# A change to a kernel

A Trainium2 kernel in Tile for eight cores. Each change is traced through the code before it is run; then its result is given, and at the end why.

## The inputs

From the reference program:

~~~python
kernel_name = 'mk_perceiver_d1_seqx_r4_0cb857'
~~~

The reference program's inputs, by name, type and shape, before any split over the cores:

~~~text
x: bfloat16 [128, 32, 256]
ctx_1024: bfloat16 [128, 257, 256]
L0_xattn_Wq: bfloat16 [256, 256]
L0_xattn_Wkv: bfloat16 [256, 512]
L0_attn_Wq: bfloat16 [256, 256]
L0_attn_Wk: bfloat16 [256, 256]
L0_attn_Wv: bfloat16 [256, 256]
L0_ffn_W1: bfloat16 [256, 64]
L0_ffn_b1: bfloat16 [64]
L0_ffn_W2: bfloat16 [64, 8]
L0_ffn_b2: bfloat16 [8]
L0_ffn_Wa: bfloat16 [8, 256, 1024]
L0_ffn_Wb: bfloat16 [8, 1024, 256]
~~~

## The kernel

This version passes the check below. Parts that the changes do not touch are left out, as marked.

~~~python
import math
import concourse.bass as bass
from concourse import mybir
from concourse.kernels.custom_comms.operand import DstId, remote_transfer
from concourse.libnrt import PhysicalAddress, get_dma_mask_from_physical, logical_to_physical_core_id
F32 = mybir.dt.float32
BF = mybir.dt.bfloat16
ACT = mybir.ActivationFunctionType
ALU = mybir.AluOpType
AX = mybir.AxisListType
NB, T, D, KL = 16, 32, 256, 257
NE, DFF = 8, 1024
NSL = 3 * NB
EARLY = 4
SPLIT = 5
GAMMA = 0.96875
ALL = ("core_a", "core_b", "hbm")
def input_shard_spec():
    return {"x": (ALL, None, None), "ctx_1024": (ALL, None, None)}
def kernel(tc, ins, outs):
    nc = tc.nc
    out = outs[0]
    with (
        tc.sbuf_pool(name="const", bufs=1) as cp,
        tc.sbuf_pool(name="main", bufs=1) as mp,
    ):
        ep_cm = tc.sbuf_pool(name="early", bufs=1)
        ep = ep_cm.__enter__()
        def wtile(shape, name):
            return cp.tile(shape, BF, name=name)
        kxd = lambda a: a[:, :].rearrange("(c p) e -> p c e", p=128)
        x_sb = ep.tile([128, 4, D], BF, name="x_sb")
        x_src = ins["x"][:, :, :].rearrange("(tt b) t d -> (b t) tt d", b=4)
        ctxn = ep.tile([128, NB, 2, D], BF, name="ctxn")
        ctxl = ep.tile([4, 4, D], BF, name="ctxl")
# ... lines 36 to 39 left out
        x_tm = ep.tile([128, 4, D], BF, name="x_tm")
        nc.sync.dma_start(out=x_sb[:, 0:2], in_=x_src[:, 0:2])
        nc.scalar.dma_start(out=x_sb[:, 2:4], in_=x_src[:, 2:4])
        nc.sync.dma_start(out=wq_x[:], in_=kxd(ins["L0_xattn_Wq"]))
        nc.scalar.dma_start(out=wkv_x[:, :, 0:D], in_=kxd(ins["L0_xattn_Wkv"])[:, :, 0:D])
        nc.sync.dma_start(out=ctxl[:], in_=ctx[:, 256:257, :].rearrange("(g j) k d -> j g (k d)", j=4))
        for g in range(4):
            for h in range(2):
                bs = slice(4 * g + 2 * h, 4 * g + 2 * h + 2)
                nc.sync.dma_start(out=ctxn[:, bs].rearrange("p b c d -> p b (c d)"), in_=ctx[bs, 0:256, :].rearrange("b (p c) d -> p b (c d)", c=2))
        nc.sync.dma_start(out=wkv_x[:, :, D:2 * D], in_=kxd(ins["L0_xattn_Wkv"])[:, :, D:2 * D])
        nc.sync.dma_start(out=wv_a[:], in_=kxd(ins["L0_attn_Wv"]))
        nc.sync.dma_start(out=x_tm[:], in_=ins["x"][:, :, :].rearrange("b (a q) d -> (b a) q d", a=8))
        nc.sync.dma_start(out=wq_a[:], in_=kxd(ins["L0_attn_Wq"]))
        nc.sync.dma_start(out=wk_a[:], in_=kxd(ins["L0_attn_Wk"]))
        nc.sync.dma_start(out=w1[:], in_=kxd(ins["L0_ffn_W1"]))
        nc.sync.dma_start(out=w2[:], in_=ins["L0_ffn_W2"][:, :])
        nc.sync.dma_start(out=b1[:], in_=ins["L0_ffn_b1"][:].rearrange("(h o) -> h o", o=1))
        nc.sync.dma_start(out=b2[:], in_=ins["L0_ffn_b2"][:].rearrange("(o e) -> o e", o=1))
        wa, wb = [], []
        for e in range(NE):
            wa.append(wtile([128, 2, DFF], f"wa{e}"))
            wb.append(wtile([128, 8, D], f"wb{e}"))
        def load_expert(e):
            return [nc.sync.dma_start(out=wa[e][:], in_=ins["L0_ffn_Wa"][e].rearrange("(c p) f -> p c f", p=128)),
                    nc.sync.dma_start(out=wb[e][:], in_=ins["L0_ffn_Wb"][e].rearrange("(c p) d -> p c d", p=128))]
        for e in range(EARLY):
            load_expert(e)
        PE, SA, DV, PL = (getattr(mybir.EngineType, n) for n in ("PE", "Activation", "DVE", "Pool"))
        man_cm = tc.manual_schedule(engines={PE, SA, DV, PL})
        man_cm.__enter__()
        nc.scalar.preload_act_table_set("exp_and_others")
        zeros = cp.tile([128, 512], BF, name="zeros")
        nc.vector.memset(zeros[:], 0.0)
        identf = cp.tile([128, 128], F32, name="identf")
        nc.gpsimd.memset(identf[:], 0.0)
        nc.gpsimd.affine_select(out=identf[:], in_=identf[:], compare_op=ALU.not_equal, fill=1.0, base=0,
                                pattern=[[-1, 128]], channel_multiplier=1)
        nhalf = cp.tile([128, 4], F32, name="nhalf")
        nc.gpsimd.memset(nhalf[:], -0.5)
        plk = ep.tile([128, 4, 128], BF, name="plk")
        nc.gpsimd.memset(plk[:], 0.0)
        ident = cp.tile([128, 128], BF, name="ident")
        nc.vector.tensor_copy(out=ident[:], in_=identf[:])
        delta = cp.tile([128, T], F32, name="delta")
        nc.vector.tensor_reduce(out=delta[:], in_=identf[:].rearrange("p (j t) -> p t j", t=T), axis=AX.X, op=ALU.add)
        bsel = cp.tile([128, NB], BF, name="bsel")
        t8sel = cp.tile([128, 8], F32, name="t8sel")
        bmask = cp.tile([128, 4], BF, name="bmask")
        with nc.allow_low_precision(reason="0/1 values"):
            nc.vector.tensor_reduce(out=bmask[:], in_=identf[:].rearrange("p (j t) -> p j t", t=T), axis=AX.X, op=ALU.add)
            nc.vector.tensor_reduce(out=bsel[:], in_=identf[:].rearrange("p (b a) -> p b a", b=NB), axis=AX.X, op=ALU.add)
        nc.vector.tensor_reduce(out=t8sel[:], in_=identf[:].rearrange("p (b a) -> p a b", b=NB), axis=AX.X, op=ALU.add)
        def normalise(eng, dst, src, sc_):
            eng.tensor_scalar(out=dst, in0=src, scalar1=sc_[0], scalar2=sc_[1], op0=ALU.subtract, op1=ALU.mult)
        aT = mp.tile([128, 2, 512], BF, name="aT")
        aTt = ep.tile([128, 2, 512], BF, name="aTt")
        xn2 = ep.tile([128, 4, D], BF, name="xn2")
        xn2T = ep.tile([128, 2, 512], BF, name="xn2T")
        dv = mp.tile([128, 4, T], BF, name="dv")
        lp_cm = tc.sbuf_pool(name="ln", bufs=4)
        lp = lp_cm.__enter__()
        psz_cm, psm_cm = tc.psum_pool(name="psZ", bufs=2), tc.psum_pool(name="psM", bufs=2)
        psz, psm = psz_cm.__enter__(), psm_cm.__enter__()
        psx_cm = tc.psum_pool(name="psX", bufs=1)
        psx = psx_cm.__enter__()
        px = [psx.tile([128, 2, D], F32, name=f"px{h}") for h in range(2)]
        ap_cm, psa_cm = tc.sbuf_pool(name="attn", bufs=3), tc.psum_pool(name="psA", bufs=2)
        ap, psa = ap_cm.__enter__(), psa_cm.__enter__()
        def pmm(shape, dt, name):
            return psm.tile(shape, dt, name=name, tag="mm")
        def ppc(shape, dt, name):
            return psa.tile(shape, dt, name=name, tag="pc")
        def dummy(n):
            for i in range(n):
                nc.tensor.matmul(px[i % 2][:].rearrange("p q d -> p (q d)"), lhsT=zeros[:, 0:128], rhs=zeros[:], start=True, stop=True)
        dummy(6)
        st1, mv1, rs1, rp1, rn1 = (lp.tile([128, 4, k], F32, name=f"ln1{i}") for i, k in enumerate((6, 2, 1, 1, 1)))
        nm1 = lp.tile([128, 2], F32, name="nm1")
        xn = ep.tile([128, 4, D], BF, name="xn")
# ... lines 120 to 123 left out
        for g in range(2, 4):
            nc.vector.bn_stats(out=st1[:, g, :], in_=x_sb[:, g, :])
            if g == 2:
                nc.vector.tensor_scalar(out=nm1[:].unsqueeze(2), in0=mv1[:, 0:2, 0:1], scalar1=-1.0, scalar2=None, op0=ALU.mult)
        for g in range(2, 4):
            nc.vector.bn_aggr(out=mv1[:, g, :], in_=st1[:, g, :])
        nc.vector.tensor_scalar(out=rs1[:], in0=mv1[:, :, 1:2], scalar1=1e-5, scalar2=None, op0=ALU.add)
        nc.gpsimd.tensor_tensor(out=rs1[:], in0=rs1[:], in1=nhalf[:].unsqueeze(2), op=ALU.pow)
        nc.gpsimd.tensor_scalar(out=rp1[:], in0=rs1[:], scalar1=1.0 / 16, scalar2=None, op0=ALU.mult)
        nc.gpsimd.tensor_scalar(out=rn1[:], in0=rs1[:], scalar1=-1.0 / 16, scalar2=None, op0=ALU.mult)
        for g in range(2):
            nc.scalar.activation(out=xn[:, g, :], in_=x_sb[:, g, :], func=ACT.Identity, bias=nm1[:, g:g + 1], scale=1.0)
        for g in range(2, 4):
            nc.vector.tensor_scalar(out=xn[:, g, :], in0=x_sb[:, g, :], scalar1=mv1[:, g, 0:1], scalar2=None, op0=ALU.subtract)
        wT = []
        for w, name in ((wq_x, "wqT"), (wkv_x, "wkT")):
            wt = ep.tile([128, 2, D], BF, name=name)
            pt = ppc([128, 2, 2, 128], BF, "pt")
            for ec in range(2):
                for c in range(2):
                    nc.tensor.transpose(pt[:, ec, c, :], w[:, c, 128 * ec:128 * ec + 128], ident[:])
            (nc.scalar.copy if name == "wqT" else nc.vector.tensor_copy)(out=wt[:], in_=pt[:].rearrange("p e c q -> p e (c q)"))
            wT.append(wt)
        dummy(2)
        wqk = ep.tile([128, 2, D], BF, name="wqk")
        pw2 = pmm([128, 2, D], F32, "pw")
        for c in range(2):
            for ec in range(2):
                nc.tensor.matmul(pw2[:, c, :], lhsT=wT[0][:, ec, 128 * c:128 * c + 128], rhs=wT[1][:, ec, :], start=ec == 0, stop=ec == 1)
        nc.scalar.copy(out=wqk[:], in_=pw2[:])
        xnT = ep.tile([128, 2, 512], BF, name="xnT")
        pt = ppc([128, 2, 512], BF, "ptx")
# ... lines 156 to 159 left out
        selrep = cp.tile([128, 16, 128], BF, name="selrep")
        for j in range(4):
            nc.gpsimd.tensor_copy(out=selrep[:, 4 * j:4 * j + 4].rearrange("p q (b a) -> p q b a", a=8),
                                  in_=identf[:, 32 * j:32 * j + 32].rearrange("p (a q) -> p q a", q=4).unsqueeze(2).to_broadcast([128, 4, NB, 8]))
        x2 = mp.tile([128, 4, D], F32, name="x2")
        base = mp.tile([128, 4, D], F32, name="base")
        xn3b = mp.tile([128, 4, D], BF, name="xn3b")
        nreg = mp.tile([1, 4 * NE], mybir.dt.int32, name="nreg")
        s2 = mp.tile([128, 4, 128], BF, name="s2")
        b1f = mp.tile([64, 1], F32, name="b1f")
        p8 = mp.tile([128, NE, 8, NB], BF, name="p8")
        cslot = mp.tile([128, NE], F32, name="cslot")
        lg = mp.tile([128, NE], F32, name="lg")
        msk = mp.tile([128, NE], BF, name="msk")
        mask8 = cp.tile([128, 8, NSL], BF, name="mask8")
        ones16 = cp.tile([128, 128], BF, name="ones16")
        low16 = cp.tile([128, 128], BF, name="low16")
        def constants0():
            nc.gpsimd.tensor_copy(out=mask8[:], in_=t8sel[:].unsqueeze(2).to_broadcast([128, 8, NSL]))
            nc.gpsimd.tensor_copy(out=ones16[:], in_=t8sel[:, 0:1].to_broadcast([128, 128]))
            nc.gpsimd.affine_select(out=low16[:].rearrange("p (b a) -> p b a", a=8), in_=ones16[:].rearrange("p (b a) -> p b a", a=8),
                                    compare_op=ALU.is_gt, fill=0.0, base=0, pattern=[[8, NB], [0, 8]], channel_multiplier=-1)
        iota1 = cp.tile([128, NSL, NE], F32, name="iota1")
        slotpat = cp.tile([128, 8, NB], BF, name="slotpat")
        iota16 = cp.tile([128, 8, NB], F32, name="iota16")
        def constants1():
            nc.gpsimd.iota(iota1[:], pattern=[[1, NSL], [0, NE]], base=1, channel_multiplier=0, allow_small_or_imprecise_dtypes=True)
            nc.gpsimd.iota(iota16[:], pattern=[[0, 8], [1, NB]], base=2, channel_multiplier=0, allow_small_or_imprecise_dtypes=True)
            nc.gpsimd.tensor_tensor(out=iota16[:], in0=iota16[:], in1=mask8[:, :, 0:NB], op=ALU.mult)
            nc.gpsimd.tensor_scalar(out=slotpat[:], in0=iota16[:], scalar1=-1.0, scalar2=None, op0=ALU.add)
        creg = cp.tile([1, 8], mybir.dt.int32, name="creg")
        ntie = cp.tile([128, NE, NE], F32, name="ntie")
        gam = cp.tile([128, T], F32, name="gam")
        ones = cp.tile([128, 128], F32, name="ones")
        one8 = cp.tile([128, NE], F32, name="one8")
        e8 = cp.tile([128, NE], F32, name="e8")
        zT = mp.tile([128, 2, T, 64], BF, name="zT")
        w1f = mp.tile([128, 2, 64], F32, name="w1f")
        w2f = mp.tile([65, NE], F32, name="w2f")
        hr = mp.tile([65, NB, 8], F32, name="hr")
        wp2 = mp.tile([128, 8, 64], F32, name="wp2")
        cm = mp.tile([128, NE], BF, name="cm")
# ... lines 202 to 215 left out
        why = "counts of selected batches: at most 16 each and 48 in all"
        def load(ap, engine, lo, hi):
            _, v = nc.values_load_multi_w_load_instructions(ap, engines=[engine], min_val=lo, max_val=hi,
                                                            skip_runtime_bounds_check_because=why)
            return v
        onesb = cp.tile([128, 128], BF, name="onesb")
        nc.gpsimd.memset(onesb[:], 1.0)
        wvT = ep.tile([128, 2, D], BF, name="wvT")
        wvb0 = ep.tile([128, D], F32, name="wvb0")
        wvb = mp.tile([128, D], F32, name="wvb")
        wvt = mp.tile([128, 1], F32, name="wvt")
# ... lines 227 to 241 left out
        ctxT = ep.tile([128, NB, 2, KL + 1], BF, name="ctxT")
        def last_keys():
            pl_ = pmm([128, 2, NB], BF, "plast")
            for g in range(4):
                for c in range(2):
                    nc.tensor.transpose(pl_[:, c, 4 * g:4 * g + 4], ctxl[:, g, 128 * c:128 * c + 128], ident[0:4, 0:4])
            nc.vector.tensor_copy(out=ctxT[:, :, :, 256], in_=pl_[:].rearrange("p c b -> p b c"))
        def ctx_T(g, jj, engine, pool=ppc):
            pc = pool([128, 2, 2, 256], BF, "pc")
            b0 = 4 * g + 2 * jj
            for j in range(2):
                for c in range(2):
                    for kc in range(2):
                        nc.tensor.transpose(pc[:, j, c, 128 * kc:128 * kc + 128], ctxn[:, b0 + j, kc, 128 * c:128 * c + 128], ident[:])
            (nc.vector.tensor_copy if engine == DV else nc.scalar.copy)(out=ctxT[:, b0:b0 + 2, :, 0:256], in_=pc[:])
        def scores(g):
            sc = scs[g] = psz.tile([128, KL], F32, name="sc", tag="z")
            for c in range(2):
                for j in range(4):
                    nc.tensor.matmul(sc[32 * j:32 * j + 32, :], lhsT=qkT[:, c, 128 * g + 32 * j:128 * g + 32 * j + 32],
                                     rhs=ctxT[:, 4 * g + j, c, 0:KL], start=c == 0, stop=c == 1, tile_position=(0, 32 * j))
        def softmax_a(g):
            nmx = ap.tile([128, 1], F32, name="nmx")
            nc.vector.reduce_max(out=nmx[:], in_=scs[g][:], axis=AX.X)
            nc.vector.tensor_tensor(out=nmx[:], in0=nmx[:], in1=rn1[:, g, :], op=ALU.mult)
            pr = prs[g] = ap.tile([128, KL], BF, name="pr")
            sm = sums[g] = ap.tile([128, 1], F32, name="sm")
            nc.scalar.activation(out=pr[:], in_=scs[g][:], func=ACT.Exp, bias=nmx[:], scale=rp1[:, g, :], accum_out=sm[:])
        def softmax_b(g):
            nc.vector.reciprocal(out=sums[g][:], in_=sums[g][:])
            nc.vector.tensor_scalar(out=prs[g][:], in0=prs[g][:], scalar1=sums[g][:], scalar2=None, op0=ALU.mult)
            nc.vector.tensor_tensor(out=plk[:, g, 0:4], in0=bmask[:], in1=prs[g][:, 256:257].to_broadcast([128, 4]), op=ALU.mult)
        def probs_T(g):
            pp = pmm([128, 3, 128], BF, "pp")
            for kc in range(2):
                nc.tensor.transpose(pp[:, kc, :], prs[g][:, 128 * kc:128 * kc + 128], ident[:])
            nc.tensor.transpose(pp[:, 2, :], plk[:, g, :], ident[:])
            prT = prTs[g] = ap.tile([128, 3, 128], BF, name="prT")
            nc.vector.tensor_copy(out=prT[:], in_=pp[:])
        def attend(g):
            pa = pmm([128, 2, 128], F32, "pa")
            for c in range(2):
                for j in range(4):
                    for kc in range(2):
                        nc.tensor.matmul(pa[:, c, 32 * j:32 * j + 32], lhsT=ctxn[:, 4 * g + j, kc, 128 * c:128 * c + 128],
                                         rhs=prTs[g][:, kc, 32 * j:32 * j + 32], start=c + j + kc == 0, stop=False)
            for c in range(2):
                nc.tensor.matmul(pa[:, c, :], lhsT=ctxl[:, g, 128 * c:128 * c + 128], rhs=prTs[g][0:4, 2, :], start=False, stop=c == 1)
            gs = slice(128 * g, 128 * g + 128)
            nc.scalar.copy(out=aT[:, :, gs], in_=pa[:])
        def reorder(g):
            gs = slice(128 * g, 128 * g + 128)
            nc.gpsimd.tensor_copy(out=aTt[:].rearrange("p c (q x) -> p c q x", q=4)[:, :, :, 32 * g:32 * g + 32],
                                  in_=aT[:, :, gs].rearrange("p c (x q) -> p c q x", q=4))
        ln2 = {}
        def residual(g):
            po = ln2[g] = ppc([128, D], F32, "po") if g < 2 else psz.tile([128, D], F32, name="po", tag="z")
            nc.tensor.matmul(po[:], lhsT=ident[:], rhs=x_sb[:, g, :], start=True, stop=False)
        def project(g):
            po = ln2[g]
            for c in range(2):
                nc.tensor.matmul(po[:], lhsT=aT[:, c, 128 * g:128 * g + 128], rhs=wkv_x[:, c, D:2 * D], start=False, stop=c == 1)
            st, mv, rs, nm, u = (lp.tile([128, k], F32, name=f"ln2{i}") for i, k in enumerate((6, 2, 1, 1, 1)))
            nc.vector.bn_stats(out=st[:], in_=po[:])
            nc.vector.bn_aggr(out=mv[:], in_=st[:])
            nc.vector.tensor_scalar(out=rs[:], in0=mv[:, 1:2], scalar1=1e-5, scalar2=None, op0=ALU.add)
            nc.gpsimd.tensor_tensor(out=rs[:], in0=rs[:], in1=nhalf[:, 0:1], op=ALU.pow)
            ln2[g] = (po, mv[:, 0:1], rs[:], nm[:], u[:])
        def rowsum(g):
            junk = ap.tile([128, D], F32, name="junk")
            nc.vector.tensor_tensor_reduce(out=junk[:], in0=ln2[g][0][:], in1=wvb[:], scale=1.0, scalar=0.0,
                                           op0=ALU.mult, op1=ALU.add, accum_out=ln2[g][4])
        def norm2(g):
            po, mean, rs, nm, u = ln2[g]
            if g < 3:
                nc.gpsimd.tensor_scalar(out=nm, in0=mean, scalar1=rs, scalar2=-1.0, op0=ALU.mult, op1=ALU.mult)
            nc.gpsimd.tensor_scalar(out=dv[:, g, :], in0=delta[:], scalar1=u, scalar2=rs, op0=ALU.mult, op1=ALU.mult)
            if g < 3:
                nc.scalar.activation(out=xn2[:, g, :], in_=po[:], func=ACT.Identity, bias=nm, scale=rs)
            else:
                normalise(nc.vector, xn2[:, g, :], po[:], (mean, rs))
        def xn2_T(g, engine):
            pt = pmm([128, 2, 128], BF, "ptr")
            for c in range(2):
                nc.tensor.transpose(pt[:, c, :], xn2[:, g, 128 * c:128 * c + 128], ident[:])
            dst = xn2T[:].rearrange("p c (q x) -> p c q x", q=4)[:, :, :, 32 * g:32 * g + 32]
            (nc.vector.tensor_copy if engine == DV else nc.scalar.copy)(out=dst, in_=pt[:].rearrange("p c (x q) -> p c q x", q=4))
# ... lines 329 to 331 left out
        qkT = ep.tile([128, 2, 512], BF, name="qkT")
# ... lines 333 to 398 left out
        gmine = mp.tile([128, 2 * T], F32, name="gmine")
        nc.vector.tensor_copy(out=gmine[:], in_=pg[:].rearrange("p c t -> p (c t)"))
        gall = ep.tile([128, 8, 2 * T], F32, name="gall")
        with tc.collective(replica_groups=[list(range(8))], shared_outs=[gall[:]], sems=1) as cc:
            (recv,) = cc.sems
            inc = cc.remote_dma_broadcast_einops(gall[:], gmine[:], remote_sem=recv, repeat="R p f -> S p R f")
            cc.wait_inc(recv, inc, acquire=[gall[:]])
        for e in range(EARLY, NE):
            for dma in load_expert(e):
                tc.add_manual_dep(dma.ins, cc.last_trigger.ins.name,
# ... lines 409 to 411 left out
        for g in range(1, 3):
            xn2_T(g, SA)
        psa_cm.__exit__(None, None, None)
        psb_cm = tc.psum_pool(name="psB", bufs=1)
        ps1 = psb_cm.__enter__()
        constants2()
        nc.gpsimd.tensor_scalar(out=w1f[:], in0=w1[:], scalar1=1.0 / T, scalar2=None, op0=ALU.mult)
        nc.gpsimd.tensor_copy(out=w2f[0:64, :], in_=w2[:])
        nc.gpsimd.tensor_copy(out=w2f[64:65, :], in_=b2[:])
        nc.gpsimd.tensor_copy(out=b1f[:], in_=b1[:])
        xn2_T(3, DV)
        pq2 = [psz.tile([128, 2, D], F32, name="pq2", tag="z") for h in range(2)]
        q2 = ep.tile([128, 4, D], F32, name="q2")
        for q in range(4):
            for c in range(2):
                nc.tensor.matmul(pq2[q // 2][:, q % 2, :], lhsT=xn2T[:, c, 128 * q:128 * q + 128], rhs=wq_a[:, c, :], start=c == 0, stop=c == 1)
            if q % 2:
                nc.scalar.copy(out=q2[:, q - 1:q + 1, :], in_=pq2[q // 2][:])
        for q in range(4):
            for c in range(2):
                nc.tensor.matmul(px[q // 2][:, q % 2, :], lhsT=aTt[:, c, 128 * q:128 * q + 128], rhs=wkv_x[:, c, D:2 * D], start=False, stop=False)
        nc.scalar.preload_act_table_set("gelu_apprx_tanh_and_others")
        if True:
          if True:
            gsum = mp.tile([128, 2, T], BF, name="gsum")
            with nc.allow_low_precision(reason="bf16 matmul operand"):
                nc.vector.tensor_reduce(out=gsum[:].rearrange("p c t -> p (c t)"), in_=gall[:].rearrange("p r f -> p f r"), axis=AX.X, op=ALU.add)
            pm = ps1.tile([128, 2, T], F32, name="pm", tag="pg")
# ... lines 440 to 442 left out
            sTb = mp.tile([128, 2, T], BF, name="sTb")
            with nc.allow_low_precision(reason="bf16 matmul operand"):
                for dc in range(2):
                    nc.vector.tensor_tensor_scan(out=sTb[:, dc, 1:T], data0=gam[:, 1:T], data1=pm[:, dc, 1:T], initial=0.0, op0=ALU.mult, op1=ALU.add)
            nc.vector.tensor_copy(out=sTb[:, :, 0:1], in_=sTb[:, :, 1:2])
            def warm(n):
                for i in range(n):
                    nc.tensor.matmul(pz[i % 2][:], lhsT=zeros[:, 0:128], rhs=zeros[:], start=True, stop=True)
            one_pe, nb_pe, eight_pe, t_pe = load(creg[0:1, 0:4], PE, 1, 512)
            one_sa, nb_sa, _, t_sa, w_sa_, two_sa = load(creg[0:1, 0:6], SA, 1, 512)
            one_dv, nb_dv, _, t_dv = load(creg[0:1, 0:4], DV, 1, 512)
            pS = [pmm([128, 2, T, 8], F32, "pS") for h in range(2)]
            for q in range(4):
                for jj in range(4):
                    nc.tensor.matmul(pS[q // 2][:, q % 2, :, :].rearrange("p t (dc j) -> p j dc t", dc=2)[:, jj], lhsT=selrep[:, 4 * jj + q, :],
                                     rhs=sTb[:], start=True, stop=True)
            st3, mv3, rs3, nm3 = (lp.tile([128, 4, k], F32, name=f"ln3{i}", bufs=1) for i, k in enumerate((6, 2, 1, 1)))
            def product(q):
                pxq = px[q // 2][:, q % 2, :]
                prod = lp.tile([128, D], BF, name="prod")
                nc.vector.tensor_tensor(out=prod[:], in0=q2[:, q, :], in1=pS[q // 2][:, q % 2, :, :].rearrange("p t j -> p (t j)"), op=ALU.mult)
                nc.tensor.matmul(pxq, lhsT=ident[:], rhs=prod[:], start=False, stop=q % 2 == 1)
            def stats(q):
                nc.vector.bn_stats(out=st3[:, q, :], in_=px[q // 2][:, q % 2, :])
            def scale(h):
                qs = slice(2 * h, 2 * h + 2)
                for q in range(2 * h, 2 * h + 2):
                    nc.vector.bn_aggr(out=mv3[:, q, :], in_=st3[:, q, :])
                nc.vector.tensor_scalar(out=rs3[:, qs], in0=mv3[:, qs, 1:2], scalar1=1e-5, scalar2=None, op0=ALU.add)
                nc.gpsimd.tensor_tensor(out=rs3[:, qs], in0=rs3[:, qs], in1=nhalf[:, 0:2].unsqueeze(2), op=ALU.pow)
                nc.vector.tensor_scalar(out=nm3[:, qs], in0=mv3[:, qs, 0:1], scalar1=-1.0, scalar2=None, op0=ALU.mult)
                nc.gpsimd.tensor_tensor(out=nm3[:, qs], in0=nm3[:, qs], in1=rs3[:, qs], op=ALU.mult)
            def norm3(q):
                pxq = px[q // 2][:, q % 2, :]
                if q == 2:
                    normalise(nc.vector, xn3b[:, q, :], pxq, (mv3[:, q, 0:1], rs3[:, q, :]))
                else:
                    nc.scalar.activation(out=xn3b[:, q, :], in_=pxq, func=ACT.Identity, bias=nm3[:, q, :], scale=rs3[:, q, :])
            product(0)
# ... lines 482 to 494 left out
            pz = [psz.tile([128, 512], F32, name=f"pz{c}", tag="z") for c in range(2)]
            pp_ = ps1.tile([128, 2, NB], F32, name="ppool", tag="pg")
# ... lines 497 to 499 left out
            pooled = mp.tile([128, 2, NB], F32, name="pooled")
            nc.vector.tensor_copy(out=pooled[:], in_=pp_[:])
            ph = ps1.tile([64, NB], F32, name="ph", tag="small")
            for c in range(2):
                nc.tensor.matmul(ph[:], lhsT=w1f[:, c, :], rhs=pooled[:, c, :], start=c == 0, stop=c == 1)
            warm(2)
            nc.scalar.activation(out=hr[0:64, :, :], in_=ph[:].unsqueeze(2).to_broadcast([64, NB, 8]), func=ACT.Tanh, bias=b1f[:], scale=1.0)
            for q in range(4):
                nc.scalar.copy(out=x2[:, q, :], in_=px[q // 2][:, q % 2, :])
            for q in range(4):
                nc.gpsimd.tensor_tensor(out=base[:, q, :], in0=xn3b[:, q, :], in1=x2[:, q, :], op=ALU.add)
            pl = ps1.tile([128, NE], F32, name="pl", tag="small")
            nc.tensor.matmul(pl[:], lhsT=hr[:].rearrange("h b a -> h (b a)"), rhs=w2f[:], start=True, stop=True)
            warm(4)
            nc.vector.tensor_copy(out=lg[:], in_=pl[:])
            df = mp.tile([128, NE, NE], F32, name="df")
            nc.vector.tensor_tensor(out=df[:], in0=lg[:].unsqueeze(1).to_broadcast([128, NE, NE]),
                                    in1=lg[:].unsqueeze(2).to_broadcast([128, NE, NE]), op=ALU.subtract)
            nc.vector.tensor_tensor(out=df[:], in0=df[:], in1=ntie[:], op=ALU.is_gt)
            rank = mp.tile([128, NE], F32, name="rank")
            nc.vector.tensor_reduce(out=rank[:], in_=df[:], axis=AX.X, op=ALU.add)
            nc.vector.tensor_scalar(out=msk[:], in0=rank[:], scalar1=2.5, scalar2=None, op0=ALU.is_lt)
            pslot = ps1.tile([128, 4, NE], F32, name="pslot", tag="small")
            nc.tensor.matmul(pslot[:, 1, :], lhsT=ones16[:], rhs=msk[:], start=True, stop=True)
            nc.tensor.matmul(pslot[:, 0, :], lhsT=low16[:], rhs=msk[:], start=True, stop=True)
            nc.vector.tensor_tensor_scan(out=cm[:, 1:NE], data0=one8[:, 1:NE], data1=msk[:, 0:NE - 1], initial=0.0, op0=ALU.mult, op1=ALU.add)
            nreg_v = nreg[:].rearrange("o (e k) -> o e k", k=4)
            nc.vector.tensor_scalar(out=nreg_v[:, :, 1], in0=pslot[0:1, 1, :], scalar1=1.0, scalar2=None, op0=ALU.max)
            nc.vector.tensor_scalar(out=nreg_v[:, :, 0], in0=nreg_v[:, :, 1], scalar1=float(T), scalar2=None, op0=ALU.mult)
            nc.vector.scalar_tensor_tensor(out=cslot[:], in0=pslot[:, 0, :], scalar=1.0, in1=msk[:], op0=ALU.add, op1=ALU.mult)
            def gather_matrix(e):
                nc.vector.tensor_scalar(out=p8[:, e], in0=slotpat[:], scalar1=cslot[:, e:e + 1], scalar2=None, op0=ALU.is_equal)
            gather_matrix(0)
            gather_matrix(1)
            warm(2)
            nc.tensor.matmul(pslot[:, 2, :], lhsT=ones16[:], rhs=cm[:], start=True, stop=True)
            nc.tensor.matmul(pslot[:, 3, :], lhsT=low16[:], rhs=msk[:], start=True, stop=False)
            nc.tensor.matmul(pslot[:, 3, :], lhsT=ones16[:], rhs=cm[:], start=False, stop=True)
            nc.vector.tensor_copy(out=nreg_v[:, :, 2], in_=pslot[0:1, 2, :])
            slotm = mp.tile([128, NE], F32, name="slotm")
            nc.vector.scalar_tensor_tensor(out=slotm[:], in0=pslot[:, 3, :], scalar=1.0, in1=msk[:, :], op0=ALU.add, op1=ALU.mult)
            warm(2)
          nlm = mp.tile([128, 1], F32, name="nlm")
          pe = mp.tile([128, NE], F32, name="pe")
          eqs = mp.tile([128, NSL, NE], F32, name="eqs")
          wsel = mp.tile([128, NE], F32, name="wsel")
          wsum = mp.tile([128, 1], F32, name="wsum")
          weq = mp.tile([128, NSL, NE], F32, name="weq")
          wp1 = mp.tile([128, NSL], F32, name="wp1")
          def weights(step):
            if step == 0:
                nc.vector.tensor_reduce(out=nlm[:], in_=lg[:, :], axis=AX.X, op=ALU.max)
                nc.gpsimd.tensor_scalar(out=pe[:], in0=lg[:, :], scalar1=nlm[:], scalar2=None, op0=ALU.subtract)
                nc.gpsimd.tensor_tensor(out=pe[:], in0=e8[:, :], in1=pe[:], op=ALU.pow)
                nc.vector.tensor_tensor(out=eqs[:], in0=iota1[:], in1=slotm[:].unsqueeze(1).to_broadcast([128, NSL, NE]), op=ALU.is_equal)
            elif step == 1:
                nc.vector.tensor_tensor(out=wsel[:], in0=pe[:], in1=msk[:, :], op=ALU.mult)
                nc.vector.reduce_sum(out=wsum[:], in_=wsel[:], axis=AX.X)
                nc.vector.reciprocal(out=wsum[:], in_=wsum[:])
                nc.vector.tensor_scalar(out=wsel[:], in0=wsel[:], scalar1=wsum[:], scalar2=None, op0=ALU.mult)
                nc.gpsimd.tensor_tensor(out=weq[:], in0=eqs[:], in1=wsel[:].unsqueeze(1).to_broadcast([128, NSL, NE]), op=ALU.mult)
            elif step == 2:
                nc.vector.tensor_reduce(out=wp1[:], in_=weq[:], axis=AX.X, op=ALU.add)
                nc.gpsimd.tensor_tensor(out=wp2[:, :, 0:NSL], in0=mask8[:], in1=wp1[:].unsqueeze(1).to_broadcast([128, 8, NSL]), op=ALU.mult)
          psb_cm.__exit__(None, None, None)
          psx_cm.__exit__(None, None, None)
          ap_cm.__exit__(None, None, None)
          lp_cm.__exit__(None, None, None)
          ep_cm.__exit__(None, None, None)
          wp_cm = tc.sbuf_pool(name="work", bufs=2, reuse_waits="tile")
          wp = wp_cm.__enter__()
          mine = wp.tile([128, 4, D], BF, name="mine", bufs=1)
          every = wp.tile([128, 2, 8, 2, D], BF, name="every", bufs=1)
          nc.gpsimd.memset(every[:], 0.0)
          with tc.psum_pool(name="psC", bufs=2) as ps:
            xgs, hTs, regs, r_t = {}, {}, {}, {}
            def load_counts(e):
                w_pe, n_pe = load(nreg[0:1, 4 * e:4 * e + 2], PE, 1, NB * T)
                w_sa, n_sa = load(nreg[0:1, 4 * e:4 * e + 2], SA, 1, NB * T)
                n_dv, o_dv = load(nreg[0:1, 4 * e + 1:4 * e + 3], DV, 0, NSL)
                r_g, r_w = nc.tensor.shape_register(2 * e), nc.tensor.shape_register(2 * e + 1)
                one, pad = (one_pe, one_pe), [(one_pe, one_pe)] * 2
                nc.tensor.move_shape([r_g, r_w], [[(one_pe, n_pe), (nb_pe, eight_pe), *pad], [(one_pe, w_pe), one, *pad]])
                a_g, a_x, a_h = (nc.scalar.shape_register(3 * e + i) for i in range(3))
                pad = [(one_sa, one_sa)] * 2
                nc.scalar.move_shape([a_g, a_x, a_h], [[(nb_sa, t_sa), (one_sa, n_sa), *pad], [(one_sa, t_sa), (t_sa, n_sa), *pad],
                                                       [(one_sa, w_sa), (w_sa_, two_sa), *pad]])
                d_g, d_x = (nc.vector.shape_register(2 * e + i) for i in range(2))
                pad = [(one_dv, one_dv)] * 2
                nc.vector.move_shape([d_g, d_x], [[(nb_dv, t_dv), (one_dv, n_dv), *pad], [(one_dv, t_dv), (t_dv, n_dv), *pad]])
                regs[e] = (r_g, r_w, a_g, a_x, a_h, d_g, d_x, o_dv)
                if e >= SPLIT:
                    r_t[e] = nc.tensor.shape_register(16 + e)
                    nc.tensor.move_shape([r_t[e]], [[(one_pe, nb_pe), (t_pe, n_pe), (one_pe, one_pe), (one_pe, one_pe)]])
            def gather(e):
                r_g, _, a_g, a_x, _, d_g, d_x, _ = regs[e]
                xg = xgs[e] = wp.tile([128, 2, NB, T], BF, name="xg")
                for c in range(2):
                    pgt = pmm([128, 4, 8, NB], F32, "pgt")
                    for q in range(4):
                        nc.tensor.matmul(pgt[:, q].shape_from_register(r_g), lhsT=xn3b[:, q, 128 * c:128 * c + 128],
                                         rhs=p8[:, e].shape_from_register(r_g), start=True, stop=True)
                    src = pgt[:].rearrange("p q a s -> p s (q a)")
                    if c == 0:
                        nc.vector.tensor_copy(out=xg[:, c].shape_from_register(d_x), in_=src.shape_from_register(d_g))
                    else:
                        nc.scalar.activation(out=xg[:, c].shape_from_register(a_x), in_=src.shape_from_register(a_g), func=ACT.Copy)
            def layer1(e, f2):
                _, r_w, _, _, a_h, _, _, _ = regs[e]
                if f2 == 0:
                    hTs[e] = wp.tile([128, 8, 512], BF, name="hT" if e < SPLIT else f"hT{e}", bufs=None if e < SPLIT else 1)
                ph = ps.tile([128, 2, 512], F32, name="ph2")
                for k in range(2):
                    fc = 2 * f2 + k
                    for c in range(2):
                        nc.tensor.matmul(ph[:, k, :].shape_from_register(r_w), lhsT=wa[e][:, c, 128 * fc:128 * fc + 128],
                                         rhs=xgs[e][:, c].rearrange("p s t -> p (s t)").shape_from_register(r_w), start=c == 0, stop=c == 1)
                nc.scalar.activation(out=hTs[e][:, 2 * f2:2 * f2 + 2, :].shape_from_register(a_h),
                                     in_=ph[:].shape_from_register(a_h), func=ACT.Gelu_apprx_tanh)
            def layer2(e, c, h):
                r_w, o_dv = regs[e][1], regs[e][7]
                for fc in range(4 * h, 4 * h + 4):
                    nc.tensor.matmul(pz[c][:].shape_from_register(r_w), lhsT=wb[e][:, fc, 128 * c:128 * c + 128],
                                     rhs=hTs[e][:, fc, :].shape_from_register(r_w), start=fc == 0, stop=fc == 7)
                if h == 1:
                    nc.vector.tensor_copy(out=zT[:, c, :, bass.ds(o_dv, NB)].rearrange("p t s -> p s t"),
                                          in_=pz[c][:].rearrange("p (s t) -> p s t", t=T))
            load_counts(0)
            gather(0)
            load_counts(1)
            for f2 in range(4):
                layer1(0, f2)
                if f2 == 0:
                    gather_matrix(2)
                    gather(1)
                    gather_matrix(3)
            def layer2_half(e, c, th):
                o_dv, t0 = regs[e][7], 16 * th
                pzv = pz[c][:].rearrange("p (s t) -> p s t", t=T)[:, :, t0:t0 + 16]
                for fc in range(8):
                    nc.tensor.matmul(pzv.shape_from_register(r_t[e]), lhsT=wb[e][:, fc, 128 * c:128 * c + 128],
                                     rhs=hTs[e][:, fc, :].rearrange("p (s t) -> p s t", t=T)[:, :, t0:t0 + 16].shape_from_register(r_t[e]),
                                     start=fc == 0, stop=fc == 7)
                nc.vector.tensor_copy(out=zT[:, c, t0:t0 + 16, bass.ds(o_dv, NB)].rearrange("p t s -> p s t"), in_=pzv)
            zrs = {}
            def unpack(q, engine):
                zr = zrs[q] = wp.tile([128, 4, D], BF, name="zr")
                pzr = pmm([128, 4, D], BF, "pzr")
                for j in range(4):
                    t0 = 8 * q + 2 * j
                    for c in range(2):
                        nc.tensor.transpose(pzr[:, j, 128 * c:128 * c + 128], zT[:, c, t0:t0 + 2, :].rearrange("p t s -> p (t s)"), ident[:])
                (nc.vector.tensor_copy if engine == DV else nc.scalar.copy)(out=zr[:], in_=pzr[:])
            def combine(q):
                pso = ps.tile([128, D], F32, name="pso", tag="ph2")
                for j in range(4):
                    nc.tensor.matmul(pso[:], lhsT=s2[:, j, :], rhs=zrs[q][:, j, :], start=j == 0, stop=j == 3)
                nc.vector.tensor_tensor(out=mine[:, q, :], in0=pso[:], in1=base[:, q, :], op=ALU.add)
            for e in range(NE):
                if e + 2 < NE:
                    load_counts(e + 2)
                for k in range(4):
                    if e + 1 < NE:
                        layer1(e + 1, k)
                    if k == 2 and e + 2 < NE:
                        gather(e + 2)
                        if e + 4 < NE:
                            gather_matrix(e + 4)
                    if e < SPLIT:
                        layer2(e, k // 2, k % 2)
                    elif k % 2:
                        layer2_half(e, k // 2, 0)
                if e < 3:
                    weights(e)
                if e == 3:
                    ps2 = pmm([128, 4, 128], F32, "ps2")
                    for j in range(4):
                        nc.tensor.transpose(ps2[:, j, :], wp2[:, 2 * j:2 * j + 2].rearrange("p a s -> p (a s)"), identf[:])
                    nc.vector.tensor_copy(out=s2[:], in_=ps2[:])
            layer2_half(5, 0, 1)
            layer2_half(5, 1, 1)
            unpack(0, DV)
            layer2_half(6, 0, 1)
            unpack(1, SA)
            layer2_half(6, 1, 1)
            combine(0)
            layer2_half(7, 0, 1)
            combine(1)
            layer2_half(7, 1, 1)
            unpack(2, DV)
            unpack(3, SA)
            combine(2)
            combine(3)
          man_cm.__exit__(None, None, None)
        CHIP = 8
        def outv(r0, r1, th):
            return out[16 * r0:16 * r1, :, :].rearrange("(r b) (a h q) d -> h (b a) r (q d)", b=NB, a=8, h=2)[th]
        with tc.collective(replica_groups=[list(range(CHIP))], shared_outs=[every[:]], sems=2) as cc:
            for arm in tc.SwitchCoreId([mybir.EngineType.Pool], n=256):
                rank = arm.logical % CHIP
                phys = [logical_to_physical_core_id(arm.logical - rank + r, arm.node_id_4, trn_type="TRN2") for r in range(CHIP)]
                masks = [get_dma_mask_from_physical(phys[r], phys[0]) for r in range(CHIP)]
                if rank:
                    root = PhysicalAddress.from_phys(phys[0])
                    for th in range(2):
                        cc.remote_dma_fused([remote_transfer(
                            dst_ids=[DstId(rid=root.rid, pnc=root.pnc)], dma_engine_mask=masks[rank], remote_sem=cc.sems[th].sem,
                            src=mine[:, 2 * th:2 * th + 2, :].rearrange("p q d -> p (q d)"),
                            dst=every[:, th, rank, :, :].rearrange("p q d -> p (q d)"))])
                else:
                    cc.wait_entry_barrier(synchronizes=[every[:]])
                    for th in range(2):
                        cc.wait_inc(cc.sems[th], sum(m.bit_count() for m in masks[1:]), acquire=[every[:, th, 1:CHIP]])
        def put(th):
            for i, r in enumerate((1, 3, 5)):
                n = 2 if r < 5 else 3
                (nc.scalar if i == 1 else nc.sync).dma_start(out=outv(r, r + n, th), in_=every[:, th, r:r + n].rearrange("p r q d -> p r (q d)"))
        with tc.manual_schedule(engines={SA, mybir.EngineType.SP}):
            nc.scalar.dma_start(out=outv(0, 1, 0), in_=mine[:, 0:2, :].rearrange("p q d -> p (q d)").unsqueeze(1))
            put(0)
            nc.scalar.dma_start(out=outv(0, 1, 1), in_=mine[:, 2:4, :].rearrange("p q d -> p (q d)").unsqueeze(1))
            put(1)
        psm_cm.__exit__(None, None, None)
        psz_cm.__exit__(None, None, None)
        wp_cm.__exit__(None, None, None)
~~~

## The check

Each version is built for the chip and then run in the instruction-level simulator with its race detector on. The run must end, and the outputs must be finite and agree with the reference within bounds. A version can fail by a data race, a semaphore race, a deadlock, NaN or inf, wrong values, a read of memory that it has not written, or a refusal by the build. The simulator fills memory that was never written with NaN and refuses most reads of bytes that still belong to an earlier tile. Tile gives a tile its slot at its first write; tiles of one tag take their slots in the order in which the code first writes them, while other ready work may be reordered; a deadlock over slots is found when the kernel is built. The race detector takes semaphore waits and drains, with what follows from them, as order. Queue order serves between TensorE's matmuls and transposes, except in the row-tile case below; on another engine it does not order a compute instruction's write after an earlier compute instruction's read, whatever the distance. It also counts as data races, when nothing orders them, two engines on one PSUM bank and 32-partition quadrant, reads included; two matmuls from different row tiles of one tiling mode into one bank and quadrant; and two Pool instructions in which different Q7 cores both read or both write the same 16 partitions, the cores being counted from each operand's start partition. A wait on an engine's compute instruction covers its earlier compute instructions. Most reads of SBUF or PSUM bytes last written under another tensor's name are refused, padding included.

## Change 1, to the kernel above

~~~diff
--- before.py
+++ after.py
@@ -12,7 +12,8 @@
 NE, DFF = 8, 1024
 NSL = 3 * NB
 EARLY = 4
-SPLIT = 5
+SPLIT = 4
+PIECES = [(0, 16), (16, 8), (24, 8)]
 GAMMA = 0.96875
 ALL = ("core_a", "core_b", "hbm")
 def input_shard_spec():
@@ -569,10 +570,10 @@
           wp_cm = tc.sbuf_pool(name="work", bufs=2, reuse_waits="tile")
           wp = wp_cm.__enter__()
           mine = wp.tile([128, 4, D], BF, name="mine", bufs=1)
-          every = wp.tile([128, 2, 8, 2, D], BF, name="every", bufs=1)
+          every = wp.tile([128, 8, 4, D], BF, name="every", bufs=1)
           nc.gpsimd.memset(every[:], 0.0)
           with tc.psum_pool(name="psC", bufs=2) as ps:
-            xgs, hTs, regs, r_t = {}, {}, {}, {}
+            xgs, hTs, regs, r_t, r_q = {}, {}, {}, {}, {}
             def load_counts(e):
                 w_pe, n_pe = load(nreg[0:1, 4 * e:4 * e + 2], PE, 1, NB * T)
                 w_sa, n_sa = load(nreg[0:1, 4 * e:4 * e + 2], SA, 1, NB * T)
@@ -589,8 +590,9 @@
                 nc.vector.move_shape([d_g, d_x], [[(nb_dv, t_dv), (one_dv, n_dv), *pad], [(one_dv, t_dv), (t_dv, n_dv), *pad]])
                 regs[e] = (r_g, r_w, a_g, a_x, a_h, d_g, d_x, o_dv)
                 if e >= SPLIT:
-                    r_t[e] = nc.tensor.shape_register(16 + e)
-                    nc.tensor.move_shape([r_t[e]], [[(one_pe, nb_pe), (t_pe, n_pe), (one_pe, one_pe), (one_pe, one_pe)]])
+                    r_t[e] = nc.tensor.shape_register(16 + e - SPLIT)
+                    r_q[e] = nc.tensor.shape_register(16 + NE - 2 * SPLIT + e)
+                    nc.tensor.move_shape([r_t[e], r_q[e]], [[(one_pe, k), (t_pe, n_pe), (one_pe, one_pe), (one_pe, one_pe)] for k in (nb_pe, eight_pe)])
             def gather(e):
                 r_g, _, a_g, a_x, _, d_g, d_x, _ = regs[e]
                 xg = xgs[e] = wp.tile([128, 2, NB, T], BF, name="xg")
@@ -633,14 +635,26 @@
                     gather_matrix(2)
                     gather(1)
                     gather_matrix(3)
-            def layer2_half(e, c, th):
-                o_dv, t0 = regs[e][7], 16 * th
-                pzv = pz[c][:].rearrange("p (s t) -> p s t", t=T)[:, :, t0:t0 + 16]
-                for fc in range(8):
-                    nc.tensor.matmul(pzv.shape_from_register(r_t[e]), lhsT=wb[e][:, fc, 128 * c:128 * c + 128],
-                                     rhs=hTs[e][:, fc, :].rearrange("p (s t) -> p s t", t=T)[:, :, t0:t0 + 16].shape_from_register(r_t[e]),
-                                     start=fc == 0, stop=fc == 7)
-                nc.vector.tensor_copy(out=zT[:, c, t0:t0 + 16, bass.ds(o_dv, NB)].rearrange("p t s -> p s t"), in_=pzv)
+            def layer2_piece(e, piece, pzs, cs):
+                o_dv, (t0, tn) = regs[e][7], PIECES[piece]
+                reg = (r_q if piece else r_t)[e]
+                for c in cs:
+                    for fc in range(8):
+                        nc.tensor.matmul(pzs[c].rearrange("p (s t) -> p s t", t=T)[:, :, t0:t0 + tn].shape_from_register(reg),
+                                         lhsT=wb[e][:, fc, 128 * c:128 * c + 128],
+                                         rhs=hTs[e][:, fc, :].rearrange("p (s t) -> p s t", t=T)[:, :, t0:t0 + tn].shape_from_register(reg),
+                                         start=fc == 0, stop=fc == 7)
+            def first_piece(e, c):
+                layer2_piece(e, 0, [z[:] for z in pz], [c])
+                t0, tn = PIECES[0]
+                nc.vector.tensor_copy(out=zT[:, c, t0:t0 + tn, bass.ds(regs[e][7], NB)].rearrange("p t s -> p s t"),
+                                      in_=pz[c][:].rearrange("p (s t) -> p s t", t=T)[:, :, t0:t0 + tn])
+            def late_piece(e, piece):
+                pzt = ps.tile([128, 2, 512], F32, name="pzt", tag="ph2")
+                layer2_piece(e, piece, [pzt[:, 0, :], pzt[:, 1, :]], [0, 1])
+                t0, tn = PIECES[piece]
+                nc.vector.tensor_copy(out=zT[:, :, t0:t0 + tn, bass.ds(regs[e][7], NB)].rearrange("p c t s -> p c s t"),
+                                      in_=pzt[:].rearrange("p c (s t) -> p c s t", t=T)[:, :, :, t0:t0 + tn])
             zrs = {}
             def unpack(q, engine):
                 zr = zrs[q] = wp.tile([128, 4, D], BF, name="zr")
@@ -649,9 +663,11 @@
                     t0 = 8 * q + 2 * j
                     for c in range(2):
                         nc.tensor.transpose(pzr[:, j, 128 * c:128 * c + 128], zT[:, c, t0:t0 + 2, :].rearrange("p t s -> p (t s)"), ident[:])
-                (nc.vector.tensor_copy if engine == DV else nc.scalar.copy)(out=zr[:], in_=pzr[:])
+                for j, en in ((0, DV), (2, SA)) if engine is None else ((0, engine),):
+                    js = slice(j, j + 2) if engine is None else slice(0, 4)
+                    (nc.vector.tensor_copy if en == DV else nc.scalar.copy)(out=zr[:, js], in_=pzr[:, js])
             def combine(q):
-                pso = ps.tile([128, D], F32, name="pso", tag="ph2")
+                pso = psz.tile([128, D], F32, name="pso", tag="z")
                 for j in range(4):
                     nc.tensor.matmul(pso[:], lhsT=s2[:, j, :], rhs=zrs[q][:, j, :], start=j == 0, stop=j == 3)
                 nc.vector.tensor_tensor(out=mine[:, q, :], in0=pso[:], in1=base[:, q, :], op=ALU.add)
@@ -668,7 +684,7 @@
                     if e < SPLIT:
                         layer2(e, k // 2, k % 2)
                     elif k % 2:
-                        layer2_half(e, k // 2, 0)
+                        first_piece(e, k // 2) if e < NE - 1 else None
                 if e < 3:
                     weights(e)
                 if e == 3:
@@ -676,49 +692,50 @@
                     for j in range(4):
                         nc.tensor.transpose(ps2[:, j, :], wp2[:, 2 * j:2 * j + 2].rearrange("p a s -> p (a s)"), identf[:])
                     nc.vector.tensor_copy(out=s2[:], in_=ps2[:])
-            layer2_half(5, 0, 1)
-            layer2_half(5, 1, 1)
+            late_piece(4, 1)
+            first_piece(7, 0)
+            first_piece(7, 1)
+            late_piece(5, 1)
             unpack(0, DV)
-            layer2_half(6, 0, 1)
+            late_piece(6, 1)
             unpack(1, SA)
-            layer2_half(6, 1, 1)
+            late_piece(7, 1)
             combine(0)
-            layer2_half(7, 0, 1)
+            late_piece(4, 2)
             combine(1)
-            layer2_half(7, 1, 1)
-            unpack(2, DV)
-            unpack(3, SA)
+            unpack(2, None)
+            late_piece(5, 2)
+            late_piece(6, 2)
             combine(2)
+            late_piece(7, 2)
+            unpack(3, None)
             combine(3)
           man_cm.__exit__(None, None, None)
         CHIP = 8
-        def outv(r0, r1, th):
-            return out[16 * r0:16 * r1, :, :].rearrange("(r b) (a h q) d -> h (b a) r (q d)", b=NB, a=8, h=2)[th]
-        with tc.collective(replica_groups=[list(range(CHIP))], shared_outs=[every[:]], sems=2) as cc:
+        SENDS = [(0, 2), (2, 1), (3, 1)]
+        def outv(r0, r1, q0, n):
+            return out[16 * r0:16 * r1, :, :].rearrange("(r b) (a q) d -> (b a) r q d", b=NB, a=8)[:, :, q0:q0 + n, :]
+        with tc.collective(replica_groups=[list(range(CHIP))], shared_outs=[every[:]], sems=len(SENDS)) as cc:
             for arm in tc.SwitchCoreId([mybir.EngineType.Pool], n=256):
                 rank = arm.logical % CHIP
                 phys = [logical_to_physical_core_id(arm.logical - rank + r, arm.node_id_4, trn_type="TRN2") for r in range(CHIP)]
                 masks = [get_dma_mask_from_physical(phys[r], phys[0]) for r in range(CHIP)]
                 if rank:
                     root = PhysicalAddress.from_phys(phys[0])
-                    for th in range(2):
+                    for i, (q0, n) in enumerate(SENDS):
                         cc.remote_dma_fused([remote_transfer(
-                            dst_ids=[DstId(rid=root.rid, pnc=root.pnc)], dma_engine_mask=masks[rank], remote_sem=cc.sems[th].sem,
-                            src=mine[:, 2 * th:2 * th + 2, :].rearrange("p q d -> p (q d)"),
-                            dst=every[:, th, rank, :, :].rearrange("p q d -> p (q d)"))])
+                            dst_ids=[DstId(rid=root.rid, pnc=root.pnc)], dma_engine_mask=masks[rank], remote_sem=cc.sems[i].sem,
+                            src=mine[:, q0:q0 + n, :].rearrange("p q d -> p (q d)"),
+                            dst=every[:, rank, q0:q0 + n, :].rearrange("p q d -> p (q d)"))])
                 else:
                     cc.wait_entry_barrier(synchronizes=[every[:]])
-                    for th in range(2):
-                        cc.wait_inc(cc.sems[th], sum(m.bit_count() for m in masks[1:]), acquire=[every[:, th, 1:CHIP]])
-        def put(th):
-            for i, r in enumerate((1, 3, 5)):
-                n = 2 if r < 5 else 3
-                (nc.scalar if i == 1 else nc.sync).dma_start(out=outv(r, r + n, th), in_=every[:, th, r:r + n].rearrange("p r q d -> p r (q d)"))
+                    for i, (q0, n) in enumerate(SENDS):
+                        cc.wait_inc(cc.sems[i], sum(m.bit_count() for m in masks[1:]), acquire=[every[:, 1:CHIP, q0:q0 + n]])
         with tc.manual_schedule(engines={SA, mybir.EngineType.SP}):
-            nc.scalar.dma_start(out=outv(0, 1, 0), in_=mine[:, 0:2, :].rearrange("p q d -> p (q d)").unsqueeze(1))
-            put(0)
-            nc.scalar.dma_start(out=outv(0, 1, 1), in_=mine[:, 2:4, :].rearrange("p q d -> p (q d)").unsqueeze(1))
-            put(1)
+            for i, (q0, n) in enumerate(SENDS):
+                nc.scalar.dma_start(out=outv(0, 1, q0, n), in_=mine[:, q0:q0 + n, :].unsqueeze(1))
+                for r0, r1, eng in ((1, 4, nc.sync), (4, 8, nc.scalar)):
+                    eng.dma_start(out=outv(r0, r1, q0, n), in_=every[:, r0:r1, q0:q0 + n])
         psm_cm.__exit__(None, None, None)
         psz_cm.__exit__(None, None, None)
         wp_cm.__exit__(None, None, None)
~~~

### Trace

1. The hunks in order.
 - `SPLIT` goes from 5 to 4, and `PIECES = [(0,16),(16,8),(24,8)]` is new.
 - `every` becomes `[128, 8, 4, D]`, and a dict `r_q` is added.
 - `load_counts`: tensor shape registers are renumbered and a second one is added per late expert.
 - `layer2_half` is replaced by `layer2_piece`, `first_piece` (on `pz`) and `late_piece` (new tile `pzt`, pool `ps`, tag `ph2`, 2 banks).
 - `unpack` can split its evacuation between DVE and ACT. `combine` moves `pso` from tag `ph2` to `psz` tag `z`.
 - The main loop calls `first_piece` for e = 4..6; the tail is reordered.
 - The collective gets three sends, three semaphores, a new `outv` and new output DMAs.

2. Space from `SPLIT = 4`. `hT` tiles are 8*512*2 = 8 KiB. Before: 2 shared plus `hT5..hT7`, 40 KiB. Now: 2 shared plus `hT4..hT7`, 48 KiB. The work pool is about 48 + `every` 16 + `mine` 2 + `xg` 4 + `zr` 4 = 74 KiB. `wa`/`wb` take 64 KiB; the other printed constants and `main` tiles come to roughly 48 KiB. Near 186 KiB against about 208, and `ep` is already released, so space is not the problem.

3. Do the shape registers collide? `r_g`, `r_w` use 0..15. `r_t`: 16+e-4 gives 16, 17, 18, 19. `r_q`: 16+8-8+e gives 20, 21, 22, 23. The old maximum was 16+7 = 23. They are distinct and no higher than before.

4. Register contents. `r_t` is (step 1, count `nb_pe` = 16), (step 32, count n). `r_q` is (step 1, count `eight_pe`), (step 32, count n). The filling of `creg` is left out in part, but `eight_pe` already serves as the count of the `a` dimension (8) in `r_g`. Pieces 1 and 2 have tn = 8, so the counts fit. Here n is `n_pe`, the number of batches selected for expert e, at least 1.

5. `first_piece(e, c)`. The matmul writes columns 32s+0..15 of `pz[c]` for s < n only. The copy reads all 16 values of s. Who wrote s >= n? `warm(n)` issues `nc.tensor.matmul(pz[i % 2][:], ... rhs=zeros[:], start=True, stop=True)` over all 512 columns of the same tiles, and experts 0..3 add only finite values. The full read is therefore of bytes under `pz`'s own name. That closes it for piece 0.

6. `late_piece(e, piece)`. The same question for `pzt = ps.tile([128, 2, 512], F32, name="pzt", tag="ph2")`.
 - Writers: only `layer2_piece`, through `...[:, :, t0:t0 + tn].shape_from_register(reg)`. With e = 4, piece 1 and an example n = 6, it writes columns 32s+16..32s+23 for s = 0..5 in each of the two banks.
 - Reader: `in_=pzt[:].rearrange("p c (s t) -> p c s t", t=T)[:, :, :, t0:t0 + tn]`, with no register shape, so s = 0..15. Columns for s = 6..15 are read too.
 - No memset and no `warm` touches `pzt`.

7. Could n be 16 for every late expert? `msk` takes rank < 2.5, three experts per batch, so the counts sum to 48 over 8 experts of 16 batches each. All four late experts at 16 would need 64, more than 48. At least one late expert has n < 16 for any input, and an average count is 6. The read beyond the written slots is therefore certain.

8. What lies in those bytes? The slot of tag `ph2` last held a `ph2` tile of `layer1`, written through `r_w` for the first 32*n columns per bank and read only through `a_h`. Columns further out hold an earlier tile's data, or nothing. No case gives them the name `pzt` at the first call on each slot. The spare slots in `zT` would be overwritten by the next expert, but the DVE read of PSUM happens first, and the check refuses a read of bytes last written under another tensor's name.

9. Does an earlier user of `ph2` show the same full read? `layer1` reads `ph[:].shape_from_register(a_h)`, limited to w elements. The old `pso` was fully written by its matmul. The old second half used `pz`, covered by `warm`. The unrestricted read is new with `pzt`.

10. `zT` order. Piece 1 copies run 4, 5, 6, 7 and piece 2 copies 4, 5, 6, 7; piece 0 runs 4, 5, 6 in the loop, then 7. Each t range is ascending in e, so spill slots are overwritten correctly. `unpack(2)` needs t 16..23 and follows `late_piece(7, 1)`; `unpack(3)` needs t 24..31 and follows `late_piece(7, 2)`.

11. `unpack(q, None)`: `pzr` is 4*256*2 = 2 KiB, one bank, read by DVE on `[:, 0:2]` and by ACT on `[:, 2:4]`. Is that a bank conflict? The Trainium skill's PSUM page says two readers on one bank and quadrant collide. Both reads are of one tile, and Tile orders same-bank accesses of two engines within a tensor, so it costs time only.

12. `combine` on tag `z`: the last reads of `pz[0]` and `pz[1]` are in `first_piece(7, ...)`, issued before `combine(0)`. Two slots serve four `pso` tiles, each released by its own DVE add. No cycle. Each `pso` is written over all 256 columns before it is read.

13. `every` and the sends. Sends cover q 0..1, 2, 3, disjoint and complete. Each has its own semaphore with the sum of mask bits of ranks 1..7 and an acquire of `every[:, 1:8, q0:q0+n]`. The output reads ranks 1..3 and 4..7, plus `mine` for rank 0. In `outv`, b has stride 8192 and a has stride 1024, 8*1024 = 8192, so (b a) merges; t = 4a+q matches the old 4a+2h+q. No fault here.

14. Weighing. Shapes, registers, order, collective and space hold. The one fault is step 6: `late_piece(4, 1)` or a following call evacuates all 16 slots of a fresh PSUM tile in which only n were written. It follows from the code on any schedule. The build sees the access pattern as full, so the refusal should come in the simulator, as a read of bytes that still belong to an earlier tile or were never written, before NaN or wrong values could be compared. The forecast is a refused read.

Verdict before the run: it reads memory that it has not written, or goes out of bounds (chance of passing: 6 in 100).

### Result

The version read memory that it had not written, or went out of bounds.

~~~text
concourse.bass_interp.WorkerFailure: Worker process crashed during simulation: 1 (exit code 1), 2 (exit code 1), 3 (exit code 1), 4 (exit code 1), 5 (exit code 1), 6 (exit code 1), 7 (exit code 1), 8 (exit code 1)
Worker 1 raised RuntimeError: Attempt to read data for psum tensor pzt_1555 (id: 101) accessed memory that's potentially conflicting with
- px0_203 (line 107, id: 1)
- px1_204 (line 107, id: 2)
- ph2_1083 (line 613, id: 62)
- ph2_1243 (line 613, 
~~~

## Trying a fix

Step 6 found it: the refused read of `pzt_1555` is the full 16-slot copy in `late_piece`. The bytes beyond `n` still carry `px0_203`, `px1_204`, `ph2_1083` and `ph2_1243`; the message is cut there. Every read slot needs a prior write under `pzt`; `pz` has `warm`.

~~~diff
--- before.py
+++ after.py
@@ -652,6 +652,9 @@
             def late_piece(e, piece):
                 pzt = ps.tile([128, 2, 512], F32, name="pzt", tag="ph2")
+                t0, tn = PIECES[piece]
+                for c in range(2):
+                    nc.tensor.matmul(pzt[:, c, :].rearrange("p (s t) -> p s t", t=T)[:, :, t0:t0 + tn], lhsT=zeros[:, 0:128],
+                                     rhs=zeros[:, 0:NB * tn].rearrange("p (s t) -> p s t", t=tn), start=True, stop=True)
                 layer2_piece(e, piece, [pzt[:, 0, :], pzt[:, 1, :]], [0, 1])
-                t0, tn = PIECES[piece]
                 nc.vector.tensor_copy(out=zT[:, :, t0:t0 + tn, bass.ds(regs[e][7], NB)].rearrange("p c t s -> p c s t"),
                                       in_=pzt[:].rearrange("p c (s t) -> p c s t", t=T)[:, :, :, t0:t0 + tn])
~~~

The zero matmul writes exactly the 16 by 8 columns per bank that the DVE copy reads, so every byte is finite and named `pzt`. The expert's matmuls follow in TensorE queue order, and their `start=fc == 0` overwrites the first `n` slots. No space is added, and `zeros` stays live. The tail, split `unpack` and three sends have not yet run, so a hidden fault there is the main risk. Chance of passing: 85 in 100.

The patched version passed the check.

The run confirms that writing the 16 groups of eight columns under `pzt` closes the refused read; the tail, the split `unpack` and the three sends passed with it, none tested alone, and the patched version was not run on a chip. It cures the fault and gives up no part of the change, at the price of 16 added matmuls over eight calls. Limiting the DVE copy by a shape register is another place to mend, not tried here.

## Why change 1 failed

The rule is the check's: most reads of bytes last written under another tensor's name are refused, however the next user of the slot is laid out. Formerly `pz`, fully written by `warm`, protected the same 16-slot read; a fresh tile of tag `ph2` brings no such write with it.

On a chip (not run) likely only the checker objects. By the PSUM page `start=True` clears bits, not data, so the spare slots hold stale, apparently finite values. The next expert overwrites them; after expert 7, the slots from 48 on that its copy reaches remain, and `wp2` fills only `0:NSL`. Their zero weight rests on left-out lines.

The trace in hindsight. Steps 6 and 7 decided it. Step 8 is false in "The spare slots in `zT` would be overwritten by the next expert": after expert 7 there is none, and the slots from 48 on that its 16-slot copy reaches (to 63 minus its count) would keep the stale values. The patched version puts zeros there in the two late pieces. The other recounted figures hold: 74 KiB of work pool, registers 16 to 23. Steps 10 to 13 are supported by the patched version, which keeps the reordered tail, the split `unpack`, `pso` on tag `z` and three sends. Step 2's "roughly 48 KiB" was an estimate; the build settles the space. Step 4 leaned on left-out `creg` lines.

To carry over. When a matmul output limited by a shape register moves from a long-lived, fully written PSUM tile to a fresh one, compare the register's count with the extent of the evacuating copy, and find who wrote the remainder under the new name.
